# A change to a kernel

A Trainium2 kernel in Tile for eight cores. Each change is traced through the code before it is run; then its result is given, and at the end why.

## The inputs

From the reference program:

~~~python
kernel_name = 'mk_sandwich_d1_jaxref_r4_b49a8e'
~~~

The reference program's inputs, by name, type and shape, before any split over the cores:

~~~text
L0_attn_input_tensor: bfloat16 [8, 1024, 256]
L0_attn_Wx: bfloat16 [512, 256]
L0_attn_Wz: bfloat16 [512, 256]
L0_attn_conv_w: bfloat16 [512, 1, 4]
L0_attn_conv_b: bfloat16 [512]
L0_attn_Wb: bfloat16 [512, 512]
L0_attn_Wc: bfloat16 [512, 512]
L0_attn_Wdt: bfloat16 [8, 512]
L0_attn_b_dt: bfloat16 [8]
L0_attn_log_a: bfloat16 [8]
L0_attn_d_param: bfloat16 [8]
L0_attn_gn_w: bfloat16 [512]
L0_attn_gn_b: bfloat16 [512]
L0_attn_Wout: bfloat16 [256, 512]
L0_ffn_w1: bfloat16 [1024, 256]
L0_ffn_b1: bfloat16 [1024]
L0_ffn_w2: bfloat16 [256, 1024]
L0_ffn_b2: bfloat16 [256]
~~~

## The kernel

This version passes the check below.

~~~python
import ml_dtypes
import numpy as np
import concourse.bass as bass
from concourse import mybir
from concourse.libnrt import PhysicalAddress, logical_to_physical_core_id
from concourse.replica_groups import get_dma_mask_from_physical
AF = mybir.ActivationFunctionType
OP = mybir.AluOpType
BF = mybir.dt.bfloat16
F32 = mybir.dt.float32
EPS = 1e-5
P = 128
def input_shard_spec():
    return {"L0_attn_input_tensor": (("core_a", "core_b", "hbm"), None, None)}
def _bc(ap, n):
    return ap.unsqueeze(len(ap.shape)).to_broadcast([*ap.shape, n])
def kernel(tc, ins, outs):
    nc = tc.nc
    out = outs[0]
    pe, dve, act, pool = nc.tensor, nc.vector, nc.scalar, nc.gpsimd
    x_in = ins["L0_attn_input_tensor"]
    Wx, Wz, Wb, Wc = (ins["L0_attn_" + n] for n in ("Wx", "Wz", "Wb", "Wc"))
    Wdt, Wout = ins["L0_attn_Wdt"], ins["L0_attn_Wout"]
    w1, w2 = ins["L0_ffn_w1"], ins["L0_ffn_w2"]
    xt = x_in[0].rearrange("(t p) d -> p t d", p=P)
    ii = np.arange(P)
    bf = ml_dtypes.bfloat16
    cf32 = np.zeros((P, 4, P), np.float32)
    cf32[:, 0] = ii[:, None] <= ii[None, :]
    cf32[:, 1] = ii[:, None] > ii[None, :]
    cf32[:, 2] = np.eye(P)
    cf32[:, 3] = (ii[:, None] // 64 == ii[None, :] // 64) / 64.0
    d_cf32 = nc.inline_tensor(cf32, name="c_f32")
    d_ident = nc.inline_tensor(np.eye(P).astype(bf), name="c_ident")
    cen = (np.eye(256) - 1.0 / 256).reshape(2, P, 256).transpose(1, 0, 2)
    d_cen = nc.inline_tensor(np.ascontiguousarray(cen).astype(bf), name="c_cen")
    rr = np.zeros((47, 4, 8, P), np.float32)
    for hp in range(4):
        rr[hp:12:4, hp] = 1.0
    for i in range(32):
        rr[15 + i, :, :, i::32] = 1.0
    d_rhs = nc.inline_tensor(rr.reshape(47, 4096).astype(bf), name="c_rhs")
    ll = np.ones((35, 8, 4, P), np.float32)
    for i in range(32):
        for b in range(4):
            ll[3 + i, :, b] = np.where(ii > 32 * b + i, -30000.0, 0.0)
    d_lhs = nc.inline_tensor(ll.reshape(35, 4096).astype(bf), name="c_lhs")
    with (
        tc.sbuf_pool(name="const", bufs=1) as cp,
        tc.sbuf_pool(name="work", bufs=2) as wp,
        tc.psum_pool(name="psA", bufs=4) as psA,
        tc.psum_pool(name="psY", bufs=2) as psY,
        tc.psum_pool(name="psS", bufs=2) as psS,
        tc.tile_pool(name="dram", bufs=1, space=bass.MemoryType.DRAM) as dp,
    ):
        def st(shape, dt, name):
            return cp.tile(shape, dt, name=name)
        def after(a, b):
            tc.add_manual_dep(a.ins, b.ins.name, mybir.DependencyInfo(mybir.DependencyClass.NoSync, mybir.DependencyReason.DATA), reason="order")
            return a
        ET = mybir.EngineType
        ssd_cm = tc.sbuf_pool(name="ssd", bufs=1)
        sp = ssd_cm.__enter__()
        x = st([P, 8, 256], BF, "x")
        ident = st([P, P], BF, "ident")
        cen = st([P, 2, 256], BF, "cen")
        cf = st([P, 4, P], F32, "cf")
        cw = st([P, 4, 4], BF, "cw")
        cb = st([P, 4], BF, "cb")
        wdt_n = st([8, 512], BF, "wdt_n")
        won = st([P, 2, 512], BF, "won")
        dpar = st([P, 4], BF, "dpar")
        loga = st([P, 8], BF, "loga")
        bdt = st([P, 8], BF, "bdt")
        gnw = st([P, 4], BF, "gnw")
        gnb = st([P, 4], BF, "gnb")
        b1 = st([P, 8], BF, "b1")
        b2 = st([1, 256], BF, "b2")
        w2n = st([P, 2, 1024], BF, "w2n")
        for q in range(4):
            (nc.scalar if q % 2 else nc.sync).dma_start(out=x[:, 2 * q:2 * q + 2, :], in_=xt[:, 2 * q:2 * q + 2, :])
        nc.gpsimd.dma_start(out=ident[:], in_=d_ident[:, :])
        lnt = nc.scalar.preload_act_table_set("natural_log_exp_and_others")
        nc.gpsimd.dma_start(out=cw[:], in_=ins["L0_attn_conv_w"][:, :, :].rearrange("(c p) o k -> p c (o k)", p=P))
        nc.gpsimd.dma_start(out=cb[:], in_=ins["L0_attn_conv_b"][:].rearrange("(c p) -> p c", p=P))
        for hh in range(2):
            nc.gpsimd.dma_start(out=dpar[hh * 64:(hh + 1) * 64, :], in_=ins["L0_attn_d_param"][:].rearrange("(a b) -> b a", b=2)[hh:hh + 1, :].to_broadcast([64, 4]))
        nc.gpsimd.dma_start(out=wdt_n[:], in_=Wdt[:, :])
        def load_T(w, rows, cols, name, eng):
            t = st([P, cols // P, rows], BF, name)
            for k in range(cols // P):
                eng.dma_start_transpose(out=t[:, k, :], in_=w[:, k * P:(k + 1) * P])
            return t
        wxT = load_T(Wx, 512, 256, "wxT", nc.sync)
        wzT = load_T(Wz, 512, 256, "wzT", nc.sync)
        rhsD = sp.tile([P, 4, 8, P], BF, name="rhsD")
        lhsD = sp.tile([P, 8, 4, P], BF, name="lhsD")
        nc.sync.dma_start(out=cf[:], in_=d_cf32[:, :, :])
        nc.sync.dma_start(out=bdt[:], in_=ins["L0_attn_b_dt"][:].unsqueeze(0).to_broadcast([P, 8]))
        nc.sync.dma_start(out=loga[:], in_=ins["L0_attn_log_a"][:].unsqueeze(0).to_broadcast([P, 8]))
        wbT = load_T(Wb, 512, 512, "wbT", nc.sync)
        wcT = load_T(Wc, 512, 512, "wcT", nc.sync)
        for hh in range(2):
            nc.sync.dma_start(out=rhsD[hh * 64:hh * 64 + 47, :, :, :].rearrange("p h c i -> p (h c i)"), in_=d_rhs[:, :])
            nc.sync.dma_start(out=lhsD[hh * 64 + 12:hh * 64 + 47, :, :, :].rearrange("p c b j -> p (c b j)"), in_=d_lhs[:, :])
        nc.sync.dma_start(out=cen[:], in_=d_cen[:, :, :])
        nc.sync.dma_start(out=won[:], in_=Wout[:, :].rearrange("(t p) k -> p t k", p=P))
        w1T = load_T(w1, 1024, 256, "w1T", nc.sync)
        nc.sync.dma_start(out=w2n[:], in_=w2[:, :].rearrange("(t p) k -> p t k", p=P))
        nc.sync.dma_start(out=gnw[:], in_=ins["L0_attn_gn_w"][:].rearrange("(c p) -> p c", p=P))
        nc.sync.dma_start(out=gnb[:], in_=ins["L0_attn_gn_b"][:].rearrange("(c p) -> p c", p=P))
        nc.sync.dma_start(out=b1[:], in_=ins["L0_ffn_b1"][:].rearrange("(c p) -> p c", p=P))
        nc.sync.dma_start(out=b2[:], in_=ins["L0_ffn_b2"][:].unsqueeze(0))
        tri, ups, idf, blk = (cf[:, i, :] for i in range(4))
        zt = st([P, 512], BF, "zt")
        dve.memset(zt[:], 0.0)
        xp = st([P, 4, 1028], BF, "xp")
        dve.memset(xp[:, :, 0:4], 0.0)
        mhalf = st([P, 8], F32, "mhalf")
        pool.memset(mhalf[:], -0.5)
        ones_bf = st([P, P], BF, "ones_bf")
        onesf = st([P, P], F32, "onesf")
        def warm(n):
            psw = psS.tile([P, 512], F32, name="pss")
            for i in range(n):
                pe.matmul(psw[:], lhsT=zt[:, 0:P], rhs=zt[:], start=True, stop=True)
        warm(10)
        def rstd(o, v, s=1.0):
            if s == 1.0:
                pool.tensor_scalar(out=o, in0=v, scalar1=EPS, scalar2=None, op0=OP.add)
            else:
                pool.tensor_scalar(out=o, in0=v, scalar1=s, scalar2=EPS, op0=OP.mult, op1=OP.add)
            pool.tensor_tensor(out=o, in0=o, in1=mhalf[:, 0:o.shape[-1]], op=OP.pow)
        def ln_stats(src, mv):
            bst = wp.tile([P, 6], F32, name="bst", bufs=4)
            dve.bn_stats(out=bst[:], in_=src)
            dve.bn_aggr(out=mv, in_=bst[:])
        xnT = st([P, 2, 1024], BF, "xnT")
        mv1 = st([P, 8, 2], F32, "mv1")
        rs1 = st([P, 8], F32, "rs1")
        xn = st([P, 8, 256], BF, "xn")
        cwf = st([P, 16], F32, "cwf")
        cbf = st([P, 4], F32, "cbf")
        dpf = st([P, 4], F32, "dpf")
        dg = st([P, 8, P], BF, "dg")
        dgd = st([P, 4, P], BF, "dgd")
        epst = st([P, 1], F32, "epst")
        dve.memset(epst[:], EPS)
        def ln1_stats(q):
            q2 = slice(2 * q, 2 * q + 2)
            bst = [wp.tile([P, 6], F32, name="bst", bufs=4) for _ in range(2)]
            for i in range(2):
                dve.bn_stats(out=bst[i][:], in_=x[:, 2 * q + i, :])
            for i in range(2):
                dve.bn_aggr(out=mv1[:, 2 * q + i, :], in_=bst[i][:])
            act.activation(out=rs1[:, q2], in_=mv1[:, q2, 1], func=AF.Ln, bias=epst[:])
            return act.activation(out=rs1[:, q2], in_=rs1[:, q2], func=AF.Exp, scale=-0.5)
        def ln1_apply(q):
            ps = psY.tile([P, 2, 256], BF, name="psy")
            for t in (2 * q, 2 * q + 1):
                dve.tensor_scalar(out=xn[:, t, :], in0=x[:, t, :], scalar1=mv1[:, t, 0:1], scalar2=rs1[:, t:t + 1], op0=OP.subtract, op1=OP.mult)
                for k in range(2):
                    pe.transpose(ps[:, k, (t % 2) * P:(t % 2 + 1) * P], xn[:, t, k * P:(k + 1) * P], ident[:])
            act.copy(out=xnT[:, :, q * 256:(q + 1) * 256], in_=ps[:])
        with tc.manual_schedule(engines={ET.Activation, ET.DVE}):
            ln1_stats(0)
            ln1_stats(1)
            ln1_apply(0)
            ln1_stats(2)
            ln1_apply(1)
            lnl = ln1_stats(3)
            ln1_apply(2)
            ln1_apply(3)
        after(nc.scalar.preload_act_table_set("silu_and_others"), lnl)
        pool.tensor_copy(cwf[:], cw[:].rearrange("p a b -> p (a b)"))
        pool.tensor_copy(cbf[:], cb[:])
        for i in range(8):
            pool.tensor_scalar(out=dg[:, i, :], in0=ident[:], scalar1=cwf[:, i:i + 1], scalar2=None, op0=OP.mult)
        pool.tensor_copy(dpf[:], dpar[:])
        for i in range(4):
            pool.tensor_scalar(out=dgd[:, i, :], in0=ident[:], scalar1=dpf[:, i:i + 1], scalar2=None, op0=OP.mult)
        pool.memset(ones_bf[:], 1.0)
        pool.memset(onesf[:], 1.0)
        sz = st([P, 4, 1024], BF, "sz")
        xc = st([P, 4, 1024], BF, "xc")
        def proj(wT, src, kk, m, n):
            ps = psA.tile([P, 512], F32, name="psa")
            for k in range(kk):
                pe.matmul(ps[:], lhsT=wT[:, k, m * P:(m + 1) * P], rhs=src[:, k, n * 512:(n + 1) * 512], start=k == 0, stop=k == kk - 1)
            return ps
        def conv_pe(m, n):
            ps = psA.tile([P, 512], F32, name="psa")
            for j in range(4):
                pe.matmul(ps[:], lhsT=dg[:, m * 4 + j, :], rhs=xp[:, m, 1 + j + n * 512:1 + j + (n + 1) * 512], start=j == 0, stop=j == 3)
            act.activation(out=xc[:, m, n * 512:(n + 1) * 512], in_=ps[:], func=AF.Silu, bias=cbf[:, m:m + 1])
        def conv_dve(m, n):
            acc = wp.tile([P, 512], F32, name="cacc", bufs=2)
            for j in range(4):
                src = xp[:, m, 1 + j + n * 512:1 + j + (n + 1) * 512]
                w = cwf[:, m * 4 + j:m * 4 + j + 1]
                if j == 0:
                    dve.tensor_scalar(out=acc[:], in0=src, scalar1=w, scalar2=None, op0=OP.mult)
                else:
                    dve.scalar_tensor_tensor(out=acc[:], in0=src, scalar=w, in1=acc[:], op0=OP.mult, op1=OP.add)
            return act.activation(out=xc[:, m, n * 512:(n + 1) * 512], in_=acc[:], func=AF.Silu, bias=cbf[:, m:m + 1])
        for n in range(2):
            for m in (2, 3, 0, 1):
                ps = proj(wxT, xnT, 2, m, n)
                (dve.tensor_copy if m >= 2 else act.copy)(out=xp[:, m, 4 + n * 512:4 + (n + 1) * 512], in_=ps[:])
        for n in range(2):
            for m in range(2):
                conv_pe(m, n)
            for m in (2, 3):
                last = conv_dve(m, n)
        for n in range(2):
            for m in range(4):
                ps = proj(wzT, xnT, 2, m, n)
                zl = act.activation(out=sz[:, m, n * 512:(n + 1) * 512], in_=ps[:], func=AF.Silu)
        wdtT = st([P, 4, 8], BF, "wdtT")
        pst = psS.tile([P, 4, 8], BF, name="pss")
        for k in range(4):
            pe.transpose(pst[:, k, :], wdt_n[:, k * P:(k + 1) * P], ident[0:8, 0:8])
        dve.tensor_copy(wdtT[:], pst[:])
        psd = psS.tile([P, 64], F32, name="pss")
        for c in range(8):
            for k in range(4):
                pe.matmul(psd[:, c * 8:(c + 1) * 8], lhsT=xc[:, k, c * P:(c + 1) * P], rhs=wdtT[:, k, :], start=k == 0, stop=k == 3)
        lnx = after(nc.scalar.preload_act_table_set("natural_log_exp_and_others"), last)
        after(lnx, zl)
        dtr = st([P, 2, 4, 8], F32, "dtr")
        for b in range(2):
            dve.tensor_tensor(out=dtr[:, b].rearrange("p a c -> p c a"), in0=psd[:].rearrange("p (c a b) -> p c a b", b=2, a=4)[:, :, :, b],
                              in1=bdt[:].rearrange("p (a b) -> p a b", b=2)[:, :, b].unsqueeze(1).to_broadcast([P, 8, 4]), op=OP.add)
        dts = st([P, 64], F32, "dts")
        dtf = dtr[:].rearrange("p b a c -> p (b a c)")
        sab = st([P, 64], F32, "sab")
        dve.scalar_tensor_tensor(out=sab[:], in0=dtf, scalar=-1.0, in1=dtf, op0=OP.mult, op1=OP.min)
        after(act.activation(out=sab[:], in_=sab[:], func=AF.Exp), lnx)
        act.activation(out=sab[:], in_=sab[:], func=AF.Ln, bias=1.0)
        dve.scalar_tensor_tensor(out=dts[:], in0=dtf, scalar=0.0, in1=sab[:], op0=OP.max, op1=OP.add)
        ea = st([P, 2, 4], F32, "ea")
        fe = act.activation(out=ea[:], in_=loga[:].rearrange("p (a b) -> p b a", b=2), func=AF.Exp)
        after(fe, lnx)
        dA = st([P, 2, 64], F32, "dA")
        ldt = st([P, 64], F32, "ldt")
        dve.tensor_scalar(out=ldt[:], in0=dts[:], scalar1=1e-30, scalar2=None, op0=OP.max)
        act.activation(out=ldt[:], in_=ldt[:], func=AF.Ln)
        for s in range(2):
            dve.scalar_tensor_tensor(out=dA[:, s].rearrange("p (h c) -> p h c", c=8), in0=dts[:].rearrange("p (h c) -> p h c", c=8), scalar=(-1.0, 1.0)[s],
                                     in1=_bc(ea[:].rearrange("p a b -> p (a b)"), 8), op0=OP.mult, op1=OP.mult)
        bT = st([P, 4, 1024], BF, "bT")
        cT = st([P, 4, 1024], BF, "cT")
        def evac(wT, dst, m):
            for n in range(2):
                ps = proj(wT, xc, 4, m, n)
                (dve.tensor_copy if n else act.copy)(out=dst[:, m, n * 512:(n + 1) * 512], in_=ps[:])
        evac(wbT, bT, 0)
        evac(wbT, bT, 1)
        psc = psS.tile([P, 4, P], F32, name="pss")
        pe.matmul(psc[0:64, 0, :], lhsT=dA[:, 0], rhs=tri, start=True, stop=True)
        pe.matmul(psc[0:64, 1, :], lhsT=dA[:, 1], rhs=tri, start=True, stop=False)
        pe.matmul(psc[0:64, 1, :], lhsT=ldt[:], rhs=idf, start=False, stop=True)
        pe.matmul(psc[:, 2, 0:64], lhsT=ups, rhs=dA[:, 0], start=True, stop=False)
        pe.matmul(psc[:, 2, 0:64], lhsT=idf, rhs=ldt[:], start=False, stop=True)
        pe.matmul(psc[:, 3, 0:64], lhsT=onesf[:], rhs=dA[:, 0], start=True, stop=True)
        ecum = st([64, P], BF, "ecum")
        act.activation(out=ecum[:], in_=psc[0:64, 0, :], func=AF.Exp)
        escr = dp.tile([2, 4096], BF, name="escr")
        E = st([P, 4, 1024], BF, "E")
        spl = st([64, 3, P], BF, "spl")
        spn = st([64, 3, 4, P], BF, "spn")
        rem = st([64, 2, P], F32, "rem")
        def split(o, v, rm):
            n = o.shape[2] if len(o.shape) == 4 else 0
            w = (lambda a: a.unsqueeze(1).to_broadcast([64, n, P])) if n else (lambda a: a)
            f = (lambda r: o[:, r, 0]) if n else (lambda r: o[:, r])
            dve.tensor_copy(o[:, 0], w(v))
            dve.tensor_tensor(out=rm, in0=v, in1=f(0), op=OP.subtract)
            dve.tensor_copy(o[:, 1], w(rm))
            dve.tensor_tensor(out=rm, in0=rm, in1=f(1), op=OP.subtract)
            dve.tensor_copy(o[:, 2], w(rm))
        split(spl[:], psc[0:64, 0, :], rem[:, 0])
        split(spn[:], psc[0:64, 1, :], rem[:, 1])
        nc.sync.dma_start(out=escr[:].rearrange("b (h i) -> (b h) i", i=P), in_=ecum[:])
        for hh in range(2):
            for r in range(3):
                nc.sync.dma_start(out=rhsD[hh * 64 + 12 + r:hh * 64 + 13 + r, :, :, :].rearrange("o h c i -> o (h c i)"), in_=spl[hh * 32:(hh + 1) * 32, r, :])
            if hh == 0:
                for b in range(2):
                    nc.sync.dma_start(out=E[b * 64:(b + 1) * 64, :, :].rearrange("p a t -> p (a t)"), in_=escr[b:b + 1, :].to_broadcast([64, 4096]))
        for hh in range(2):
            for r in range(3):
                nc.gpsimd.dma_start(out=lhsD[hh * 64 + 4 * r:hh * 64 + 4 * r + 4, :, :, :].rearrange("p c b j -> p c (b j)"), in_=spn[hh * 32:(hh + 1) * 32, r, :, :].rearrange("p b j -> p (b j)"))
        wdec = st([P, 2, 4, 8], F32, "wdec")
        act.activation(out=wdec[:].rearrange("p b a c -> p (b a c)"), in_=psc[:, 2, 0:64], func=AF.Exp)
        cdec = st([P, 2, 4, 8], F32, "cdec")
        act.activation(out=cdec[:].rearrange("p b a c -> p (b a c)"), in_=psc[:, 3, 0:64], func=AF.Exp)
        cdh = st([P, 4, 8], F32, "cdh")
        for hh in range(2):
            pool.tensor_copy(cdh[hh * 64:(hh + 1) * 64, :, :], cdec[hh * 64:(hh + 1) * 64, hh, :, :])
        evac(wbT, bT, 2)
        evac(wbT, bT, 3)
        w1s = st([P, 2, 1024], BF, "w1s")
        w2s = st([P, 8, 256], BF, "w2s")
        woc = st([P, 4, 256], BF, "woc")
        al2 = st([P, 2], F32, "al2")
        cm = st([P, 2, 256], BF, "cm")
        def wprep(i):
            if i < 4:
                k, s = i // 2, i % 2
                if s == 0:
                    act.activation(out=w1s[:, k, :], in_=w1T[:, k, :], func=AF.Sign)
                else:
                    pool.tensor_tensor(out=w1T[:, k, :], in0=w1T[:, k, :], in1=w1s[:, k, :], op=OP.mult)
            elif i < 6:
                k = i - 4
                act.activation(out=w2s[:, 4 * k:4 * k + 4, :].rearrange("p a b -> p (a b)"), in_=w2n[:, k, :], func=AF.Abs, accum_out=al2[:, k:k + 1])
            else:
                k = i - 6
                act.activation(out=w2n[:, k, :], in_=w2n[:, k, :], func=AF.Sign)
        def centre_wo():
            for j in range(2):
                ps = psA.tile([P, 2, 256], F32, name="psa")
                for i in range(2):
                    k = 2 * j + i
                    for d in range(2):
                        pe.matmul(ps[:, i, :], lhsT=won[:, d, k * P:(k + 1) * P], rhs=cen[:, d, :], start=d == 0, stop=d == 1)
                act.copy(out=woc[:, 2 * j:2 * j + 2, :], in_=ps[:])
        for i in range(4):
            wprep(i)
        xtk = sp.tile([P, 8, 512], BF, name="xtk")
        bw = sp.tile([P, 8, 512], BF, name="bw")
        ct = E
        def tok_major(c):
            pst = psY.tile([P, 2, 512], BF, name="psy")
            for k in range(4):
                pe.transpose(pst[:, 0, k * P:(k + 1) * P], xc[:, k, c * P:(c + 1) * P], ident[:])
            for k in range(4):
                pe.transpose(pst[:, 1, k * P:(k + 1) * P], bT[:, k, c * P:(c + 1) * P], ident[:])
            act.copy(out=xtk[:, c, :], in_=pst[:, 0, :])
            for b in range(2):
                dve.tensor_tensor(out=bw[:, c, :].rearrange("p (a b q) -> p a b q", b=2, q=64)[:, :, b], in0=pst[:, 1, :].rearrange("p (a b q) -> p a b q", b=2, q=64)[:, :, b],
                                  in1=_bc(wdec[:, b, :, c], 64), op=OP.mult)
        def ct_part(m):
            pool.tensor_tensor(out=ct[:, m, :], in0=cT[:, m, :], in1=E[:, m, :], op=OP.mult)
        y = st([P, 4, 1024], BF, "y")
        ysz = st([P, 4, 1024], BF, "ysz")
        yst = st([P, 3, 3, 6], F32, "yst")
        ys3 = st([P, 2, 3], F32, "ys3")
        def decay(c):
            if c > 7:
                return None
            pd = [psA.tile([P, 4, P], F32, name="psa") for g in range(2)]
            for b in range(4):
                for g in range(2):
                    hs = slice(g * 64, g * 64 + 47)
                    pe.matmul(pd[g][:, :, 32 * b:32 * b + 32], lhsT=lhsD[hs, c, b, :], rhs=rhsD[hs, :, c, 32 * b:32 * b + 32], start=True, stop=True)
            ls = []
            for g in range(2):
                l = wp.tile([P, 4, P], BF, name="L", bufs=4)
                act.activation(out=l[:], in_=pd[g][:], func=AF.Exp)
                ls.append(l)
            return ls
        def scores(c):
            if c > 7:
                return None
            cs = slice(c * P, (c + 1) * P)
            ps = [psA.tile([P, 4, P], F32, name="psa") for g in range(2)]
            for hp in range(4):
                for g in range(2):
                    hs = slice(g * 64, (g + 1) * 64)
                    pe.matmul(ps[g][:, hp, :], lhsT=bT[hs, hp, cs], rhs=cT[hs, hp, cs], start=True, stop=True)
            return ps
        def masked(ps, ls):
            if ps is None:
                return None
            Ms = []
            for g in range(2):
                m = wp.tile([P, 4, P], BF, name="M", bufs=4)
                dve.tensor_tensor(out=m[:], in0=ps[g][:], in1=ls[g][:], op=OP.mult)
                Ms.append(m)
            return Ms
        def state_in(c):
            if c > 6:
                return None
            pss = psS.tile([P, 4, 64], F32, name="pss")
            for hp in range(4):
                for hh in range(2):
                    hq = slice(hp * P + hh * 64, hp * P + (hh + 1) * 64)
                    pe.matmul(pss[hh * 64:(hh + 1) * 64, hp, :], lhsT=bw[:, c, hq], rhs=xtk[:, c, hq], start=True, stop=True)
            return pss
        b1f = st([P, 8], F32, "b1f")
        b2s = st([1, 1], F32, "b2s")
        b2c = st([1, 256], BF, "b2c")
        pool.tensor_copy(b1f[:], b1[:])
        order = tc.manual_schedule(engines={ET.PE, ET.DVE, ET.Activation})
        order.__enter__()
        for m in range(4):
            evac(wcT, cT, m)
            ct_part(m)
            if m == 3:
                L0 = decay(0)
            tok_major(2 * m)
            if m == 3:
                ps0 = scores(0)
                M = masked(ps0, L0)
                Ln = decay(1)
            if m < 3:
                wprep(4 + m)
            tok_major(2 * m + 1)
        S = None
        for c in range(8):
            cs = slice(c * P, (c + 1) * P)
            Lnn = decay(c + 2)
            pss = state_in(c)
            psn = scores(c + 1)
            if c < 7:
                Sn = wp.tile([P, 4, 64], BF, name="Sn", bufs=3)
                if S is None:
                    dve.tensor_copy(Sn[:], pss[:])
                else:
                    tmp = wp.tile([P, 4, 64], F32, name="stmp")
                    pool.tensor_tensor(out=tmp[:], in0=S[:], in1=_bc(cdh[:, :, c], 64), op=OP.mult)
                    dve.tensor_tensor(out=Sn[:], in0=tmp[:], in1=pss[:], op=OP.add)
            if c == 7:
                warm(3)
            psy = psY.tile([P, 4, P], F32, name="psy")
            for hp in range(4):
                for hh in range(2):
                    hq = slice(hp * P + hh * 64, hp * P + (hh + 1) * 64)
                    pe.matmul(psy[hh * 64:(hh + 1) * 64, hp, :], lhsT=xtk[:, c, hq], rhs=M[hh][:, hp, :], start=hp == 0, stop=False)
            for hp in range(4):
                pe.matmul(psy[:, hp, :], lhsT=dgd[:, hp, :], rhs=xc[:, hp, cs], start=False, stop=S is None and hp == 3)
            if S is not None:
                for hp in range(4):
                    for hh in range(2):
                        hs = slice(hh * 64, (hh + 1) * 64)
                        pe.matmul(psy[hs, hp, :], lhsT=S[hs, hp, :], rhs=ct[hs, hp, cs], start=False, stop=hp == 3)
            M, Ln = masked(psn, Ln), Lnn
            if c < 7:
                S = Sn
            if c < 7:
                act.copy(out=y[:, :, cs], in_=psy[:])
            if c == 2:
                wprep(7)
            if c == 5:
                dve.tensor_reduce(out=b2s[:], in_=b2[:], op=OP.add, axis=mybir.AxisListType.X)
                dve.tensor_scalar(out=b2s[:], in0=b2s[:], scalar1=1.0 / 256, scalar2=None, op0=OP.mult)
                dve.tensor_scalar(out=b2c[:], in0=b2[:], scalar1=b2s[:], scalar2=None, op0=OP.subtract)
                for k in range(2):
                    dve.tensor_scalar(out=al2[:, k:k + 1], in0=al2[:, k:k + 1], scalar1=1.0 / 1024, scalar2=None, op0=OP.mult)
                for k in range(2):
                    dve.tensor_scalar(out=cm[:, k, :], in0=cen[:, k, :], scalar1=al2[:, k:k + 1], scalar2=None, op0=OP.mult)
            bns = {4: [(0, 0), (1, 0)], 5: [(2, 0), (3, 0)], 6: [(0, 1), (1, 1), (2, 1), (3, 1)], 7: [(0, 2), (1, 2), (2, 2), (3, 2)]}
            for hp, a in bns.get(c, ()):
                lo, hi = ((0, 512), (512, 896), (896, 1024))[a]
                src = psy[:, hp, :] if a == 2 else y[:, hp, lo:hi]
                if hp < 3:
                    dve.bn_stats(out=yst[:, hp, a, :], in_=src)
                else:
                    jk = wp.tile([P, 512], BF, name="jk")
                    act.activation(out=jk[:, 0:hi - lo], in_=src, func=AF.Copy, scale=1.0 / 1024, accum_out=ys3[:, 0, a:a + 1])
                    act.activation(out=jk[:, 0:hi - lo], in_=src, func=AF.Square, scale=1.0 / 32, accum_out=ys3[:, 1, a:a + 1])
        act.copy(out=y[:, :, cs], in_=psy[:])
        centre_wo()
        gmv = st([P, 4, 2], F32, "gmv")
        for hp in range(3):
            dve.bn_aggr(out=gmv[:, hp, :], in_=yst[:, hp, :, :].rearrange("p a b -> p (a b)"))
        dve.tensor_reduce(out=gmv[:, 3, :], in_=ys3[:], op=OP.add, axis=mybir.AxisListType.X)
        gms = st([P, 4], F32, "gms")
        gmg = st([P, 4], F32, "gmg")
        dve.tensor_tensor(out=gms[:, 0:3], in0=gmv[:, 0:3, 0], in1=gmv[:, 0:3, 0], op=OP.mult)
        dve.tensor_tensor(out=gmv[:, 0:3, 1], in0=gmv[:, 0:3, 1], in1=gms[:, 0:3], op=OP.add)
        w2p = []
        def w2_scaled(j):
            ps = (psA if j < 2 else psY).tile([P, 2, 256], F32, name="psa" if j < 2 else "psy")
            for i in range(2):
                k = 2 * j + i
                for d in range(2):
                    pe.matmul(ps[:, i, :], lhsT=w2n[:, d, k * P:(k + 1) * P], rhs=cm[:, d, :], start=d == 0, stop=d == 1)
            w2p.append(ps)
        def w2_out(j):
            act.copy(out=w2s[:, 2 * j:2 * j + 2, :], in_=w2p[j][:])
        w2_scaled(0)
        psg = psS.tile([P, 4, 2], F32, name="pss")
        pe.matmul(psg[:], lhsT=blk, rhs=gmv[:], start=True, stop=True)
        w2_out(0)
        for j in range(1, 4):
            w2_scaled(j)
        psa1 = psS.tile([P, 8], F32, name="pss")
        for m in range(8):
            for k in range(2):
                pe.matmul(psa1[:, m:m + 1], lhsT=w1T[:, k, m * P:(m + 1) * P], rhs=ones_bf[:, 0:1], start=k == 0, stop=k == 1)
        gm = st([P, 4, 2], F32, "gm")
        gvar = st([P, 4], F32, "gvar")
        dve.tensor_copy(gm[:], psg[:])
        dve.tensor_tensor(out=gms[:], in0=gm[:, :, 0], in1=gm[:, :, 0], op=OP.mult)
        dve.tensor_tensor(out=gvar[:], in0=gm[:, :, 1], in1=gms[:], op=OP.subtract)
        dve.tensor_scalar(out=gvar[:], in0=gvar[:], scalar1=0.0, scalar2=EPS, op0=OP.max, op1=OP.add)
        dve.tensor_tensor(out=gmg[:], in0=gm[:, :, 0], in1=gnw[:], op=OP.mult)
        act.activation(out=gvar[:], in_=gvar[:], func=AF.Ln)
        act.activation(out=gvar[:], in_=gvar[:], func=AF.Exp, scale=-0.5)
        gsc = st([P, 4], F32, "gsc")
        gbi = st([P, 4], F32, "gbi")
        dve.tensor_tensor(out=gsc[:], in0=gvar[:], in1=gnw[:], op=OP.mult)
        dve.tensor_tensor(out=gms[:], in0=gvar[:], in1=gmg[:], op=OP.mult)
        dve.tensor_tensor(out=gbi[:], in0=gnb[:], in1=gms[:], op=OP.subtract)
        al1 = st([P, 8], F32, "al1")
        ssd_cm.__exit__(None, None, None)
        ffn_cm = tc.sbuf_pool(name="ffn", bufs=1, reuse_waits="tile")
        fp = ffn_cm.__enter__()
        x1 = st([P, 8, 256], BF, "x1")
        x2T = xn[:].rearrange("p (a t) d -> p a (t d)", a=2)
        hT = st([P, 8, 1024], BF, "hT")
        yo = xnT[:].rearrange("p a (t d) -> p (a t) d", d=256)
        land = fp.tile([P, 8, 8, 256], BF, name="land")
        sq2 = st([P, 8], F32, "sq2")
        rs2 = st([P, 8], F32, "rs2")
        sq3 = st([P, 8], F32, "sq3")
        rs3 = st([P, 8], F32, "rs3")
        mv4 = st([P, 8, 2], F32, "mv4")
        rs4 = st([P, 8], F32, "rs4")
        ot = out[0].rearrange("(t p) d -> p t d", p=P)
        def rstd_act(o, v, s):
            act.activation(out=o, in_=v, func=AF.Ln, bias=epst[:], scale=s)
            act.activation(out=o, in_=o, func=AF.Exp, scale=-0.5)
        def sq_sum(src, o, **kw):
            jk = wp.tile([P, 256], BF, name="jq", bufs=4)
            return act.activation(out=jk[:, 0:256], in_=src, func=AF.Square, accum_out=o, **kw)
        ap = {}
        def yn_k(q, k, e):
            qs = slice(q * 256, (q + 1) * 256)
            if e is act:
                act.activation(out=ysz[:, k, qs], in_=y[:, k, qs], func=AF.Identity, scale=gsc[:, k:k + 1], bias=gbi[:, k:k + 1])
            else:
                e.tensor_scalar(out=ysz[:, k, qs], in0=y[:, k, qs], scalar1=gsc[:, k:k + 1], scalar2=gbi[:, k:k + 1], op0=OP.mult, op1=OP.add)
        def gate(t, n, e=dve):
            ts = slice(t * P, (t + n) * P)
            e.tensor_tensor(out=ysz[:, :, ts], in0=ysz[:, :, ts], in1=sz[:, :, ts], op=OP.mult)
        def mm(t):
            q, i = t // 2, t % 2
            if i == 0:
                ap[q] = (psA if q < 2 else psY).tile([P, 2, 256], F32, name="psa" if q < 2 else "psy")
            for k in range(4):
                pe.matmul(ap[q][:, i, :], lhsT=ysz[:, k, t * P:(t + 1) * P], rhs=woc[:, k, :], start=k == 0, stop=k == 3)
        cov = st([P, 8], F32, "cov")
        x2s, pts = {}, {}
        def ln2(t):
            sq_sum(ap[t // 2][:, t % 2, :], sq2[:, t:t + 1], scale=1.0 / 16)
        def covar(t):
            jk = wp.tile([P, 256], BF, name="jt", bufs=2)
            dve.tensor_tensor_reduce(out=jk[:], in0=ap[t // 2][:, t % 2, :], in1=x[:, t, :], scale=2.0 / 256, scalar=0.0, op0=OP.mult, op1=OP.add, accum_out=cov[:, t:t + 1])
        def var3(q):
            for t in (2 * q, 2 * q + 1):
                dve.scalar_tensor_tensor(out=sq3[:, t:t + 1], in0=sq2[:, t:t + 1], scalar=rs2[:, t:t + 1], in1=cov[:, t:t + 1], op0=OP.mult, op1=OP.add)
            for t in (2 * q, 2 * q + 1):
                dve.scalar_tensor_tensor(out=sq3[:, t:t + 1], in0=sq3[:, t:t + 1], scalar=rs2[:, t:t + 1], in1=mv1[:, t, 1:2], op0=OP.mult, op1=OP.add)
        def rs(o, v, q):
            q2 = slice(2 * q, 2 * q + 2)
            rstd(o[:, q2], v[:, q2])
        def res1(t):
            dve.scalar_tensor_tensor(out=x1[:, t, :], in0=ap[t // 2][:, t % 2, :], scalar=rs2[:, t:t + 1], in1=x[:, t, :], op0=OP.mult, op1=OP.add)
        def x2_tile(t):
            q, i = t // 2, t % 2
            if i == 0:
                x2s[q] = wp.tile([P, 2, 256], BF, name="x2", bufs=3)
                if q not in pts:
                    pts[q] = psY.tile([P, 2, 256], BF, name="psy")
            x2, pt = x2s[q], pts[q]
            dve.tensor_scalar(out=x2[:, i, :], in0=x1[:, t, :], scalar1=mv1[:, t, 0:1], scalar2=rs3[:, t:t + 1], op0=OP.subtract, op1=OP.mult)
            for k in range(2):
                pe.transpose(pt[:, k, i * P:(i + 1) * P], x2[:, i, k * P:(k + 1) * P], ident[:])
        def x2_out(q):
            dve.tensor_copy(x2T[:, :, q * 256:(q + 1) * 256], pts[q][:])
        def ffn_first(m, q):
            ps = psA.tile([P, 256], F32, name="psa")
            for k in range(2):
                pe.matmul(ps[:], lhsT=w1s[:, k, m * P:(m + 1) * P], rhs=x2T[:, k, q * 256:(q + 1) * 256], start=k == 0, stop=k == 1)
            return act.activation(out=hT[:, m, q * 256:(q + 1) * 256], in_=ps[:], func=AF.Gelu, scale=al1[:, m:m + 1], bias=b1f[:, m:m + 1])
        def ffn_bias(a, n):
            pe.matmul(a, lhsT=ones_bf[0:1, :], rhs=b2c[:].unsqueeze(1).to_broadcast([1, n, 256]) if n > 1 else b2c[:], start=True, stop=False)
        def ffn_second(a, t, m, stop):
            pe.matmul(a, lhsT=hT[:, m, t * P:(t + 1) * P], rhs=w2s[:, m, :], start=False, stop=stop)
        def residual(a, t):
            dve.scalar_tensor_tensor(out=yo[:, t, :], in0=a, scalar=rs4[:, t:t + 1], in1=x1[:, t, :], op0=OP.mult, op1=OP.add)
        acc = {}
        def second(q, m):
            if m == 0:
                if q < 3:
                    a = psS.tile([P, 2, 256], F32, name="pss")
                    ffn_bias(a[:], 2)
                    acc[q] = [a[:, 0, :], a[:, 1, :]]
                else:
                    a, b = psS.tile([P, 256], F32, name="pss"), psY.tile([P, 256], F32, name="psy")
                    ffn_bias(a[:], 1)
                    ffn_bias(b[:], 1)
                    acc[q] = [a[:], b[:]]
            for i in range(2 if q < 3 else 1):
                ffn_second(acc[q][i], 2 * q + i, m, m == 7 and (i == 1 or q == 3))
        def step(s):
            if s < 32:
                ge = ffn_first(s % 8, s // 8)
                if s == 31:
                    after(nc.scalar.preload_act_table_set("natural_log_exp_and_others"), ge)
            if s >= 2:
                q, m = (s - 2) // 8, (s - 2) % 8
                second(q, m)
                if m == 7 and q < 2:
                    norm(acc, q)
        def norm(acc, q):
            q2 = slice(2 * q, 2 * q + 2)
            if q < 3:
                for i in range(2):
                    ln_stats(acc[q][i], mv4[:, 2 * q + i, :])
                if q < 2:
                    rstd(rs4[:, q2], mv4[:, q2, 1])
                else:
                    rstd_act(rs4[:, q2], mv4[:, q2, 1], 1.0)
            for i in range(2):
                t = 2 * q + i
                if q == 3:
                    sq_sum(acc[q][i], sq2[:, t:t + 1])
                    rstd_act(rs4[:, t:t + 1], sq2[:, t:t + 1], 1.0 / 256)
                residual(acc[q][i], t)
        for k in range(4):
            yn_k(2, k, pool)
        gate(4, 2, pool)
        for k in range(3):
            yn_k(0, k, dve)
        yn_k(0, 3, act)
        for k in range(1, 4):
            yn_k(1, k, act)
        gate(0, 1)
        mm(0)
        gate(1, 1)
        mm(1)
        yn_k(1, 0, dve)
        ln2(0)
        ln2(1)
        rstd_act(rs2[:, 0:2], sq2[:, 0:2], 1.0)
        covar(0)
        covar(1)
        gate(2, 2)
        mm(2)
        mm(3)
        var3(0)
        rstd_act(rs3[:, 0:2], sq3[:, 0:2], 1.0)
        for j in range(1, 4):
            w2_out(j)
        nc.scalar.preload_act_table_set("gelu_and_others")
        res1(0)
        res1(1)
        pts[0] = psY.tile([P, 2, 256], BF, name="psy")
        mm(4)
        mm(5)
        ln2(2)
        ln2(3)
        rs(rs2, sq2, 1)
        x2_tile(0)
        x2_tile(1)
        covar(2)
        x2_out(0)
        covar(3)
        dve.tensor_scalar(out=al1[:], in0=psa1[:], scalar1=1.0 / 256, scalar2=None, op0=OP.mult)
        between = {
            0: lambda: (var3(1), rs(rs3, sq3, 1), ln2(4), ln2(5), rs(rs2, sq2, 2)),
            1: lambda: (res1(2), res1(3), covar(4), covar(5)),
            2: lambda: (var3(2), rs(rs3, sq3, 2), res1(4), res1(5)),
            4: lambda: (x2_tile(2), x2_tile(3), x2_out(1), yn_k(3, 0, pool), yn_k(3, 1, pool), yn_k(3, 2, dve), yn_k(3, 3, dve), gate(6, 2)),
            7: lambda: (mm(6), mm(7)),
            9: lambda: (ln2(6), ln2(7), rs(rs2, sq2, 3), covar(6), covar(7)),
            11: lambda: (x2_tile(4), x2_tile(5), x2_out(2)),
            12: lambda: (var3(3), rs(rs3, sq3, 3), res1(6), res1(7)),
            18: lambda: (x2_tile(6), x2_tile(7), x2_out(3)),
        }
        for s in range(34):
            step(s)
            if s in between:
                between[s]()
        for m in range(8):
            ffn_second(acc[3][1], 7, m, m == 7)
        norm(acc, 2)
        norm(acc, 3)
        order.__exit__(None, None, None)
        pieces = [slice(0, 2), slice(2, 4), slice(4, 6), slice(6, 7), slice(7, 8)]
        with tc.collective(replica_groups=[list(range(8))], shared_outs=[land[:]], sems=5) as cc:
            for arm in tc.SwitchCoreId([ET.Pool, ET.SP]):
                lg = int(arm.logical)
                r = lg % 8
                def phys(k):
                    return logical_to_physical_core_id(k, arm.node_id_4)
                if r:
                    tgt = PhysicalAddress.from_phys(phys(lg - r), node_id=arm.node_id_4)
                    mask = get_dma_mask_from_physical(phys(lg), phys(lg - r))
                    for gi, gs in enumerate(pieces):
                        cc.remote_dma(land[:, r, gs, :], yo[:, gs, :], remote_sem=cc.sems[gi], pid=tgt.pnc, routing_id=tgt.rid, dma_engine_mask=mask)
                else:
                    cc.wait_entry_barrier(synchronizes=[land[:]])
                    n = sum(bin(get_dma_mask_from_physical(phys(lg + k), phys(lg))).count("1") for k in range(1, 8))
                    for gi, gs in enumerate(pieces):
                        if gi < 3:
                            own = gs if gi < 2 else slice(4, 8)
                            for t in range(own.start, own.stop, 2):
                                nc.sync.dma_start(out=ot[:, t:t + 2, :], in_=yo[:, t:t + 2, :])
                        cc.wait_inc(cc.sems[gi], n, acquire=[land[:, :, gs, :]])
                        for t in range(gs.start, gs.stop):
                            nc.sync.dma_start(out=out[1:8, :, :].rearrange("k (t p) d -> p k t d", p=P)[:, :, t, :], in_=land[:, 1:8, t, :])
        ffn_cm.__exit__(None, None, None)
~~~

## The check

Each version is built for the chip and then run in the instruction-level simulator with its race detector on. The run must end, and the outputs must be finite and agree with the reference within bounds. A version can fail by a data race, a semaphore race, a deadlock, NaN or inf, wrong values, a read of memory that it has not written, or a refusal by the build. The simulator fills memory that was never written with NaN and refuses most reads of bytes that still belong to an earlier tile. Tile gives a tile its slot at its first write; tiles of one tag take their slots in the order in which the code first writes them, while other ready work may be reordered; a deadlock over slots is found when the kernel is built. The race detector takes semaphore waits and drains, with what follows from them, as order. Queue order serves between TensorE's matmuls and transposes, except in the row-tile case below; on another engine it does not order a compute instruction's write after an earlier compute instruction's read, whatever the distance. It also counts as data races, when nothing orders them, two engines on one PSUM bank and 32-partition quadrant, reads included; two matmuls from different row tiles of one tiling mode into one bank and quadrant; and two Pool instructions in which different Q7 cores both read or both write the same 16 partitions, the cores being counted from each operand's start partition. A wait on an engine's compute instruction covers its earlier compute instructions. Most reads of SBUF or PSUM bytes last written under another tensor's name are refused, padding included.

## Change 1, to the kernel above

~~~diff
--- before.py
+++ after.py
@@ -480,7 +480,7 @@
                     pe.matmul(ps[:, i, :], lhsT=w2n[:, d, k * P:(k + 1) * P], rhs=cm[:, d, :], start=d == 0, stop=d == 1)
             w2p.append(ps)
         def w2_out(j):
-            act.copy(out=w2s[:, 2 * j:2 * j + 2, :], in_=w2p[j][:])
+            (dve.tensor_copy if j == 3 else act.copy)(out=w2s[:, 2 * j:2 * j + 2, :], in_=w2p[j][:])
         w2_scaled(0)
         psg = psS.tile([P, 4, 2], F32, name="pss")
         pe.matmul(psg[:], lhsT=blk, rhs=gmv[:], start=True, stop=True)
@@ -500,6 +500,7 @@
         dve.tensor_tensor(out=gmg[:], in0=gm[:, :, 0], in1=gnw[:], op=OP.mult)
         act.activation(out=gvar[:], in_=gvar[:], func=AF.Ln)
         act.activation(out=gvar[:], in_=gvar[:], func=AF.Exp, scale=-0.5)
+        w2_out(1)
         gsc = st([P, 4], F32, "gsc")
         gbi = st([P, 4], F32, "gbi")
         dve.tensor_tensor(out=gsc[:], in0=gvar[:], in1=gnw[:], op=OP.mult)
@@ -539,17 +540,20 @@
             e.tensor_tensor(out=ysz[:, :, ts], in0=ysz[:, :, ts], in1=sz[:, :, ts], op=OP.mult)
         def mm(t):
             q, i = t // 2, t % 2
-            if i == 0:
-                ap[q] = (psA if q < 2 else psY).tile([P, 2, 256], F32, name="psa" if q < 2 else "psy")
+            if q == 0:
+                ap[t] = psA.tile([P, 256], F32, name="psa")[:]
+            elif i == 0:
+                a = (psA if q < 2 else psY).tile([P, 2, 256], F32, name="psa" if q < 2 else "psy")
+                ap[t], ap[t + 1] = a[:, 0, :], a[:, 1, :]
             for k in range(4):
-                pe.matmul(ap[q][:, i, :], lhsT=ysz[:, k, t * P:(t + 1) * P], rhs=woc[:, k, :], start=k == 0, stop=k == 3)
+                pe.matmul(ap[t], lhsT=ysz[:, k, t * P:(t + 1) * P], rhs=woc[:, k, :], start=k == 0, stop=k == 3)
         cov = st([P, 8], F32, "cov")
         x2s, pts = {}, {}
         def ln2(t):
-            sq_sum(ap[t // 2][:, t % 2, :], sq2[:, t:t + 1], scale=1.0 / 16)
+            sq_sum(ap[t], sq2[:, t:t + 1], scale=1.0 / 16)
         def covar(t):
             jk = wp.tile([P, 256], BF, name="jt", bufs=2)
-            dve.tensor_tensor_reduce(out=jk[:], in0=ap[t // 2][:, t % 2, :], in1=x[:, t, :], scale=2.0 / 256, scalar=0.0, op0=OP.mult, op1=OP.add, accum_out=cov[:, t:t + 1])
+            dve.tensor_tensor_reduce(out=jk[:], in0=ap[t], in1=x[:, t, :], scale=2.0 / 256, scalar=0.0, op0=OP.mult, op1=OP.add, accum_out=cov[:, t:t + 1])
         def var3(q):
             for t in (2 * q, 2 * q + 1):
                 dve.scalar_tensor_tensor(out=sq3[:, t:t + 1], in0=sq2[:, t:t + 1], scalar=rs2[:, t:t + 1], in1=cov[:, t:t + 1], op0=OP.mult, op1=OP.add)
@@ -559,7 +563,7 @@
             q2 = slice(2 * q, 2 * q + 2)
             rstd(o[:, q2], v[:, q2])
         def res1(t):
-            dve.scalar_tensor_tensor(out=x1[:, t, :], in0=ap[t // 2][:, t % 2, :], scalar=rs2[:, t:t + 1], in1=x[:, t, :], op0=OP.mult, op1=OP.add)
+            dve.scalar_tensor_tensor(out=x1[:, t, :], in0=ap[t], scalar=rs2[:, t:t + 1], in1=x[:, t, :], op0=OP.mult, op1=OP.add)
         def x2_tile(t):
             q, i = t // 2, t % 2
             if i == 0:
@@ -622,56 +626,58 @@
                     sq_sum(acc[q][i], sq2[:, t:t + 1])
                     rstd_act(rs4[:, t:t + 1], sq2[:, t:t + 1], 1.0 / 256)
                 residual(acc[q][i], t)
+        yn_k(1, 3, pool)
         for k in range(4):
             yn_k(2, k, pool)
         gate(4, 2, pool)
         for k in range(3):
             yn_k(0, k, dve)
         yn_k(0, 3, act)
-        for k in range(1, 4):
+        for k in range(1, 3):
             yn_k(1, k, act)
+        w2_out(2)
         gate(0, 1)
         mm(0)
         gate(1, 1)
         mm(1)
+        warm(3)
         yn_k(1, 0, dve)
+        w2_out(3)
+        dve.tensor_scalar(out=al1[:], in0=psa1[:], scalar1=1.0 / 256, scalar2=None, op0=OP.mult)
+        gate(2, 2)
+        mm(2)
+        mm(3)
         ln2(0)
         ln2(1)
         rstd_act(rs2[:, 0:2], sq2[:, 0:2], 1.0)
         covar(0)
         covar(1)
-        gate(2, 2)
-        mm(2)
-        mm(3)
+        ln2(2)
         var3(0)
         rstd_act(rs3[:, 0:2], sq3[:, 0:2], 1.0)
-        for j in range(1, 4):
-            w2_out(j)
-        nc.scalar.preload_act_table_set("gelu_and_others")
+        ln2(3)
+        rs(rs2, sq2, 1)
+        gl = nc.scalar.preload_act_table_set("gelu_and_others")
         res1(0)
         res1(1)
         pts[0] = psY.tile([P, 2, 256], BF, name="psy")
         mm(4)
         mm(5)
-        ln2(2)
-        ln2(3)
-        rs(rs2, sq2, 1)
         x2_tile(0)
         x2_tile(1)
         covar(2)
         x2_out(0)
         covar(3)
-        dve.tensor_scalar(out=al1[:], in0=psa1[:], scalar1=1.0 / 256, scalar2=None, op0=OP.mult)
         between = {
-            0: lambda: (var3(1), rs(rs3, sq3, 1), ln2(4), ln2(5), rs(rs2, sq2, 2)),
-            1: lambda: (res1(2), res1(3), covar(4), covar(5)),
-            2: lambda: (var3(2), rs(rs3, sq3, 2), res1(4), res1(5)),
-            4: lambda: (x2_tile(2), x2_tile(3), x2_out(1), yn_k(3, 0, pool), yn_k(3, 1, pool), yn_k(3, 2, dve), yn_k(3, 3, dve), gate(6, 2)),
-            7: lambda: (mm(6), mm(7)),
-            9: lambda: (ln2(6), ln2(7), rs(rs2, sq2, 3), covar(6), covar(7)),
+            0: lambda: (var3(1), rs(rs3, sq3, 1), res1(2), res1(3)),
+            1: lambda: (ln2(4), ln2(5), rs(rs2, sq2, 2)),
+            2: lambda: (covar(4), covar(5)),
+            5: lambda: (x2_tile(2), x2_tile(3), x2_out(1), var3(2), rs(rs3, sq3, 2), res1(4), res1(5), yn_k(3, 0, pool), yn_k(3, 1, pool), yn_k(3, 2, dve), yn_k(3, 3, dve), gate(6, 2)),
+            8: lambda: (mm(6), mm(7)),
+            10: lambda: (ln2(6), ln2(7), rs(rs2, sq2, 3), covar(6), covar(7)),
             11: lambda: (x2_tile(4), x2_tile(5), x2_out(2)),
-            12: lambda: (var3(3), rs(rs3, sq3, 3), res1(6), res1(7)),
-            18: lambda: (x2_tile(6), x2_tile(7), x2_out(3)),
+            13: lambda: (var3(3), rs(rs3, sq3, 3), res1(6), res1(7)),
+            19: lambda: (x2_tile(6), x2_tile(7), x2_out(3)),
         }
         for s in range(34):
             step(s)
~~~

### Trace

1. The hunks in the diff's order.
- `w2_out`: for j == 3 the copy out of `w2p[3]` (tag psy) into `w2s[:, 6:8, :]` moves from ScalarE to VectorE.
- `w2_out(1)` is called right after the `gvar` Exp. It reads `w2p[1]` (psa) and writes `w2s[:, 2:4, :]`.
- `mm`, `ln2`, `covar`, `res1`: `ap` is indexed by t. Tokens 0 and 1 get a psa tile `[P, 256]` each; pairs 2/3, 4/5 and 6/7 share one tile as before.
- `yn_k(1, 3)` goes to Pool, `w2_out(2)` and `w2_out(3)` move up, and a `warm(3)` (tag pss) is added. `al1`, `gate(2, 2)`, `mm(2)` and `mm(3)` move up, and `ln2(2)`, `ln2(3)` and `rs(rs2, sq2, 1)` move before the gelu preload.
- `between`: most entries are shifted by one step and some are regrouped.

2. Coverage of `w2s`. Calls: `w2_out(0)` after `psg`, `w2_out(1)` after the Exp, `w2_out(2)` after `yn_k(1, 2, act)`, `w2_out(3)` after `yn_k(1, 0, dve)`. Slices 0:2, 2:4, 4:6 and 6:8 are each written once. `w2p[1]` to `w2p[3]` are appended by `for j in range(1, 4): w2_scaled(j)`, which precedes the first new call. The first reader is `ffn_second` at s = 2. A VectorE copy from fp32 PSUM into bf16 SBUF has one PSUM input, which is legal. The old contents of `w2s`, the Abs output, are junk beside `accum_out=al2`, and `al2` is consumed for `cm` at c == 5. Closed.

3. Does the extra psa tile exhaust the four slots? Call the slots A0 to A3, filled by the two `centre_wo` tiles, `w2p[0]` and `w2p[1]`.
- `mm(0)` needs a slot. The `centre_wo` tiles are freed by `act.copy(out=woc...)`, much earlier in the ScalarE order.
- `mm(1)` takes the second of these.
- `mm(2)` takes the slot of `w2p[0]`, freed by `w2_out(0)`.
- `ffn_first(0, 0)` takes the slot of `w2p[1]`, freed by the new early `w2_out(1)`.

At step 1 the slots held may be t0, t1, pair 2/3 and the first ffn tile. `res1(0)` and `res1(1)` are the last readers of t0 and t1, and they come before step 0 on VectorE. Two slots are therefore free by step 1, and `res1(2)`, `res1(3)` in `between[0]` free a third. None of these waits on a later TensorE instruction: `res1(0)` needs `rs2[:, 0:2]`, which needs `ln2(0)` and `ln2(1)`, which need only `mm(0)` and `mm(1)`. No cycle.

4. Could psy, with two slots, deadlock? `w2p[2]` and `w2p[3]` hold both. The next first writes are `mm(4)` and then the transpose in `x2_tile(0)`; `pts[0] = psY.tile(...)` is only the call. `w2_out(2)` on ScalarE precedes the squares that follow, and `w2_out(3)` on VectorE stands before `gate(2, 2)`. Both depend only on matmuls already issued.
- After that, pair 4/5 and `pts[0]` are live; `x2_out(0)` frees `pts[0]`.
- In `between[5]`, `x2_tile(2)` gets that slot while pair 4/5 is still held; `res1(4)` and `res1(5)` then free the latter, and `x2_out(1)` frees the former.
- `mm(6)` in `between[8]`, `x2_tile(4)` at 11, `res1(7)` at 13 and `x2_tile(6)` at 19 never need a third slot.
- The psy half of `acc[3]` comes at s = 26, after `x2_out(3)` at 19.

No cycle.

5. Does the new `warm(3)` break pss? `psg` and `psa1` hold the two slots. `psg` is freed by `dve.tensor_copy(gm[:], psg[:])`, which the whole `gsc` chain, and so `mm(0)`, needs anyway. The warm tile takes that slot. `acc[0]` at s = 2 takes the slot of `psa1` (freed by the moved `al1`) or the warm tile's slot once its matmuls end; `acc[1]` at s = 10 takes the other. `acc[2]` at s = 18 follows `norm(acc, 0)` at s = 9, and `acc[3]` at s = 26 follows `norm(acc, 1)` at s = 17. The warm result is read by nobody, and `zt` is memset near the top. A later `first_mm` matmul into the same bank clears the bits for itself, as the Trainium skill's page on PSUM states. Closed.

6. Bank conflicts around the reordered reads. Tokens 0 and 1 now sit in separate tiles; a PSUM tile is padded to a bank and two live tiles share none. Pair 2/3 shares a bank: `ln2(2)` is traced after `mm(3)`, so the tracked same-bank pair makes the ScalarE read wait for the later matmul. `covar(2)` on VectorE and `ln2(2)`, `ln2(3)` on ScalarE touch one bank too. PSUM page of the Trainium skill: two readers collide as well. These pairs lie within one tensor on two engines, and Tile serialises them there. `w2_out(2)` and `w2_out(3)` read different tiles. Closed.

7. Producers before consumers for q = 1.
- `ysz[:, 0..3, 256:512]`: k = 3 by Pool (traced first), k = 1 and 2 by ScalarE, k = 0 by VectorE, all before `gate(2, 2)`. The Pool operands are SBUF, from partition 0 on all 128 partitions, so its cores keep their own partitions.
- `ln2(2)`, `ln2(3)` write `sq2[:, 2:4]` before `rs(rs2, sq2, 1)`.
- `covar(2)`, `covar(3)` write `cov` before `var3(1)` in `between[0]`.
- `res1(2)`, `res1(3)` use `rs2[:, 2:4]`, already traced.
- `x2_tile(2)` at 5 reads `x1` and `rs3` from `between[0]`.

Closed.

8. Producers for q = 2 and 3. `rs2[:, 4:6]` is set in `between[1]`, `cov` at 2, and `var3(2)`, `rs3` and `res1` at 5 before `x2_tile(4)` at 11. For q = 3: `gate(6, 2)` at 5, `mm` at 8, `ln2` and `covar` at 10, `var3`, `rs3` and `res1` at 13, `x2_tile` at 19. Deadlines for `x2T`: q = 1 is read at s = 8 (written at 5), q = 2 at s = 16 (11), q = 3 at s = 24 (19). The residual for q = 0 at s = 9 reads `x1` from `res1(0)`, and for q = 1 at s = 17 from `between[0]`. All precede.

9. Activation tables. Does an Ln or Exp fall after the gelu preload? Both `rstd_act` calls for `rs2` and `rs3` of q = 0 precede it; `rs(...)` runs as pow on Pool; `norm` for q < 2 uses `rstd` on Pool. After the preload, up to the `natural_log_exp_and_others` preload at s == 31, come Gelu, and Square, which the kernel already ran among gelus in `ln2(4)` to `ln2(7)`. The name `gl` is unused, and the ScalarE order is manual. `al1` precedes every `ffn_first`. Closed.

10. Shapes: `ap[t]` is an AP of `[P, 256]` in every case, matching `woc[:, k, :]`, `x[:, t, :]` and the `jq` tile. Odd t in q = 1 to 3 is set when i == 0, before its use. SBUF gains no tile.

11. Weighed: no fault was found in slots, order, values or legality. The riskiest new access is the first write of `mm(1)` into its own psa slot, together with step 0 of the ffn; it is closed by the early `w2_out(1)` and by `res1(0)`, `res1(1)` standing before step 0. The version is forecast to pass.

Verdict before the run: it passes the check (chance of passing: 90 in 100).

### Result

The version passed the check.

## Why change 1 passed

A near version deadlocked:

~~~text
concourse.bass_interp.DeadlockException: Deadlock detected!
Tile psy_1399 (needed by I-1400, InstMatmult from kernel.py::549) is waiting for a slot of tag 'psy' (without tag= or offset=, a tile's tag is its name) of pool 'psY' (bufs=2); all of that tag's slots are held by psy_1276, psy_1281.
If the tiles on a line above must be live at the same time, raise bufs= for their tag or give some of them another tag.
Core 0, ins I-1401, InstMatmult from kernel.py::549 deadlocked waiting for instruction I-1400, InstMatmult from kernel.py::549 to start in instruction I-1401
[cut]
~~~

From that version to this one:

~~~diff
--- before.py
+++ after.py
@@ -481,5 +481,5 @@
             w2p.append(ps)
         def w2_out(j):
-            (dve.tensor_copy if j == 2 else act.copy)(out=w2s[:, 2 * j:2 * j + 2, :], in_=w2p[j][:])
+            (dve.tensor_copy if j == 3 else act.copy)(out=w2s[:, 2 * j:2 * j + 2, :], in_=w2p[j][:])
         w2_scaled(0)
         psg = psS.tile([P, 4, 2], F32, name="pss")
@@ -627,4 +627,5 @@
                     rstd_act(rs4[:, t:t + 1], sq2[:, t:t + 1], 1.0 / 256)
                 residual(acc[q][i], t)
+        yn_k(1, 3, pool)
         for k in range(4):
             yn_k(2, k, pool)
@@ -633,6 +634,7 @@
             yn_k(0, k, dve)
         yn_k(0, 3, act)
-        for k in range(1, 4):
+        for k in range(1, 3):
             yn_k(1, k, act)
+        w2_out(2)
         gate(0, 1)
         mm(0)
@@ -641,4 +643,5 @@
         warm(3)
         yn_k(1, 0, dve)
+        w2_out(3)
         dve.tensor_scalar(out=al1[:], in0=psa1[:], scalar1=1.0 / 256, scalar2=None, op0=OP.mult)
         gate(2, 2)
@@ -666,8 +669,7 @@
         x2_out(0)
         covar(3)
-        w2_out(2)
         between = {
             0: lambda: (var3(1), rs(rs3, sq3, 1), res1(2), res1(3)),
-            1: lambda: (w2_out(3), ln2(4), ln2(5), rs(rs2, sq2, 2)),
+            1: lambda: (ln2(4), ln2(5), rs(rs2, sq2, 2)),
             2: lambda: (covar(4), covar(5)),
             5: lambda: (x2_tile(2), x2_tile(3), x2_out(1), var3(2), rs(rs3, sq3, 2), res1(4), res1(5), yn_k(3, 0, pool), yn_k(3, 1, pool), yn_k(3, 2, dve), yn_k(3, 3, dve), gate(6, 2)),
~~~

The riskiest place is the `psY` tag, with two slots. `w2_scaled(2)` and `w2_scaled(3)` fill both (`psA if j < 2 else psY`), and a slot returns only after its `w2_out` has read it. The next first writes on that tag are `mm(4)` and then the transposes of `x2_tile(0)`. Here `w2_out(2)`, on ScalarE, is written before `gate(0, 1)`, and `w2_out(3)`, on VectorE, before `gate(2, 2)`, so both reads precede, in the manual order, any work that depends on `mm(4)` or on the transposes. Each needs only matmuls issued earlier.

The near version held both copies back: `w2_out(2)`, there on VectorE, came after `x2_out(0)` and `covar(3)`, and `w2_out(3)` came inside `between[1]`. Its message says a matmul's psy tile waits while both slots are held by `psy_1276` and `psy_1281`. Line 549 is the matmul in `mm`, whose first psy tile is that of `mm(4)`; the holders' numbers lie five apart, one tile and the four matmuls of a `w2_scaled`, so they are `w2p[2]` and `w2p[3]`. TensorE stops there, so the transposes behind it never run; `x2_out(0)` waits for them, and `w2_out(2)` stands behind it on VectorE. The first ffn step also lies behind on TensorE, ahead of `w2_out(3)` on ScalarE. The rule, from the message and the order held by `manual_schedule`: a slot's last reader must not stand behind work that needs that slot.

The trace in hindsight. The forecast was right. Step 4 decided it: both psy copies precede the work that needs their slots. Step 3 holds for psa: `w2_out(1)` and the reads of tokens 0 and 1 come early enough.

Step 4 is not false, but it names the two frees in `between[5]` out of their code order: `x2_out(1)` stands before `res1(4)`. Nothing turns on it, since both frees precede `mm(6)` at 8. Step 11 puts the greatest risk on psa, where the near version's message names psy.

The pass settles the slot doubts of steps 3 to 5 at the build and the values of steps 7 and 8 in the simulator; the chip was not run.

To carry over. When copies out of PSUM are moved under a manual schedule, check for each tag, wherever all of its slots are held, whether the last reader of at least one of them stands, on its engine, before any work that depends on the next tile of that tag.
